# A change to a kernel

A Trainium2 kernel in raw Bass for eight cores. Each change is traced through the code before it is run; then its result is given, and at the end why.

## The inputs

From the reference program:

~~~python
kernel_name = 'mk_seq_postln_d1_jaxref_2048_572356'
def setup_inputs(seed: int = 0):
    np.random.seed(seed)
    _w = jnp.asarray
    def _L0_attn_setup():
        import jax, jax.numpy as jnp
        import numpy as np
        D_MODEL = 2048
        NHEAD = 16
        LN_EPS = 1e-05
        key = jax.random.key(seed)
        ks = jax.random.split(key, 6)
        scale = 1.0 / np.sqrt(D_MODEL)
        return {'x': jax.random.normal(ks[0], (4, 4096, D_MODEL), dtype=jnp.float32), 'Wq': jax.random.normal(ks[1], (D_MODEL, D_MODEL), dtype=jnp.float32) * scale, 'Wv': jax.random.normal(ks[2], (D_MODEL, D_MODEL), dtype=jnp.float32) * scale, 'Wg': jax.random.normal(ks[3], (D_MODEL, D_MODEL), dtype=jnp.float32) * scale, 'Wo': jax.random.normal(ks[4], (D_MODEL, D_MODEL), dtype=jnp.float32) * scale, 'beta': jnp.full((NHEAD,), -0.2, dtype=jnp.float32), 'ln_g': jnp.ones((D_MODEL,), dtype=jnp.float32), 'ln_b': jnp.zeros((D_MODEL,), dtype=jnp.float32)}
    _L0_attn_in = _L0_attn_setup()
    def _L0_ffn_setup():
        import jax, jax.numpy as jnp
        import numpy as np
        HIDDEN = 2048
        INTER = 8192
        BATCH, LOCAL_SEQ = (2, 4096)
        key = jax.random.key(seed)
        k1, k2, k3 = jax.random.split(key, 3)
        h_shard = jax.random.normal(k1, (BATCH, LOCAL_SEQ, HIDDEN), dtype=jnp.float32)
        w_gate_up = jax.random.normal(k2, (2 * INTER, HIDDEN), dtype=jnp.float32) * 0.02
        w_down = jax.random.normal(k3, (HIDDEN, INTER), dtype=jnp.float32) * 0.02
        return {'h_shard': h_shard, 'w_gate_up': w_gate_up, 'w_down': w_down}
    _L0_ffn_in = _L0_ffn_setup()
    _d = {
        "L0_attn_x": _L0_attn_in["x"],
        "L0_attn_Wq": _L0_attn_in["Wq"],
        "L0_attn_Wv": _L0_attn_in["Wv"],
        "L0_attn_Wg": _L0_attn_in["Wg"],
        "L0_attn_Wo": _L0_attn_in["Wo"],
        "L0_attn_beta": _L0_attn_in["beta"],
        "L0_attn_ln_g": _L0_attn_in["ln_g"],
        "L0_attn_ln_b": _L0_attn_in["ln_b"],
        "L0_ffn_w_gate_up": _L0_ffn_in["w_gate_up"],
        "L0_ffn_w_down": _L0_ffn_in["w_down"],
    }
    _x0 = _d["L0_attn_x"]
    _d["L0_attn_x"] = jax.random.normal(jax.random.fold_in(jax.random.key(seed), 1), (4, 2048, 2048), dtype=_x0.dtype)
    del _x0
    return _d
~~~

## The kernel

This version passes the check below. Parts that the changes do not touch are left out, as marked.

~~~python
import contextlib
import numpy as np
import concourse.bass as bass
import concourse.mybir as mybir
from concourse.bass_utils import run_bass_kernel_spmd
F32 = mybir.dt.float32
BF16 = mybir.dt.bfloat16
AF = mybir.ActivationFunctionType
ALU = mybir.AluOpType
AX = mybir.AxisListType
AP = bass.AP
D = 2048
TOK = 1024
INTER = 8192
H = 16
KT = D // 128
NCH = TOK // 128
NT = 512
NPAIR = INTER // 128
WP = 8
NW = NPAIR // WP
EPS = 1e-5
NPAN = 3 * KT - 4
RING = 8
GURING = 4
KB = 1024
def bank_of(g):
    return g if g < 8 else (g - 8) % 6
def panel_slot(i):
    return (4 + i) % RING
def panel_count(i):
    return (4 + i) // RING + (1 if panel_slot(i) >= 4 else 0)
def unit_of(u):
    return (u % 4, u // 4) if u < 8 else (u // 2, u % 2)
def pair_done(j):
    return 4 + j + 1 if j < 4 else 2 * j + 2
def build_program():
    nc = bass.Bass("TRN2", target_bir_lowering=False)
    dram = lambda n, sh: nc.dram_tensor(n, sh, F32, kind="ExternalInput").ap()
    x_t = dram("x_t", [128, KT * TOK])
    x_loc = dram("x_loc", [TOK, D])
    x_car = dram("x_car", [TOK, D])
    cflag = dram("cflag", [1, 1])
    wq0 = dram("wq0", [128, KT * 512])
    wpan = dram("wpan", [NPAN * 128, KT * 128])
    wo = dram("wo", [128, KT * D])
    wgu = dram("wgu", [NPAIR * 128, 2 * KT * 128])
    wd = dram("wd", [NW * 4 * 128, WP * 512])
    beta16 = dram("beta16", [1, H])
    lng_col = dram("lng_col", [128, KT])
    lnb_col = dram("lnb_col", [128, KT])
    out_loc = nc.dram_tensor("out_loc", [TOK, D], F32, kind="ExternalOutput").ap()
    es = contextlib.ExitStack()
    sem = lambda n: es.enter_context(nc.semaphore(n))
    small = lambda n, sh, dt: es.enter_context(nc.sbuf_tensor(n, sh, dt))
    arena = small("arena", [128, 192 * KB // 4], F32)
    base = nc.sbuf_base - 192 * KB
    RA, RB, RC, RD = base, base + 32 * KB, base + 64 * KB, base + 128 * KB
    at = lambda n, sh, dt, off: nc.alloc_sbuf_tensor_at(n, sh, dt, offset=off)
    act = at("act", [128, NCH * D], BF16, RA)
    xT = at("xT", [128, KT * TOK], BF16, RB)
    gu = at("gu", [128, GURING * 2 * D], BF16, RB)
    wo_s = at("wo_s", [128, KT * D], BF16, RC)
    xcar = at("xcar", [128, NCH * D], BF16, RC + 32 * KB)
    hbuf = at("hbuf", [128, 2 * WP * TOK], BF16, RC)
    wd_s = at("wd_s", [128, 4 * WP * 512], BF16, RC + 32 * KB)
    ring = at("ring", [128, RING * KT * 128], BF16, RD)
    gate = at("gate", [128, 8 * TOK], BF16, RD + 32 * KB)
    st = at("st", [128, TOK], F32, RD + 48 * KB)
    sq = at("sq", [128, TOK], F32, RD + 52 * KB)
    s1 = at("s1", [128, TOK], F32, RD + 56 * KB)
    s2 = at("s2", [128, TOK], F32, RD + 60 * KB)
    acc = at("acc", [128, NCH * D], F32, RD)
# ... lines 74 to 86 left out
    rcol = small("rcol", [128, NCH], F32)
# ... lines 88 to 90 left out
    epsc = small("epsc", [128, 1], F32)
# ... lines 92 to 98 left out
    P = [es.enter_context(nc.psum_tensor(f"p{i}", [128, 512], F32)) for i in range(8)]
    def act_k(k, n2=None):
        if n2 is None:
            return AP(act, k * 128, [[NCH * D, 128], [D, NCH], [1, 128]])
        return AP(act, n2 * 4 * D + k * 128, [[NCH * D, 128], [D, 4], [1, 128]])
    def as_chunks(t, width, off, n):
        return AP(t, off, [[width, 128], [128, n], [1, 128]])
    d_small = sem("d_small")
    d_st = [sem(f"d_st{i}") for i in range(9)]
    d_ring = [sem(f"d_ring{i}") for i in range(RING)]
    d_car, d_wo = sem("d_car"), sem("d_wo")
    d_xr = [sem(f"d_xr{i}") for i in range(NCH)]
    d_gu = [sem(f"d_gu{i}") for i in range(GURING)]
    d_wd = [sem(f"d_wd{i}") for i in range(5)]
    d_out = sem("d_out")
    s_grp, s_z, s_lst, s_wo = sem("s_grp"), sem("s_z"), sem("s_lst"), sem("s_wo")
    s_tr, s_gate, s_up, s_dn = sem("s_tr"), sem("s_gate"), sem("s_up"), sem("s_dn")
    s_iota, s_ident = sem("s_iota"), sem("s_ident")
    s_lam, s_ll, s_wexp, s_qev, s_col = sem("s_lam"), sem("s_ll"), sem("s_wexp"), sem("s_qev"), sem("s_col")
    s_sq, s_mu, s_std, s_aff, s_gsil = sem("s_sq"), sem("s_mu"), sem("s_std"), sem("s_aff"), sem("s_gsil")
    s_std2, s_xb, s_tev, s_fsil = sem("s_std2"), sem("s_xb"), sem("s_tev"), sem("s_fsil")
    s_fsq, s_fstd, s_on2 = sem("s_fsq"), sem("s_fstd"), sem("s_on2")
    s_x0, s_wmul, s_wred, s_e, s_scan = sem("s_x0"), sem("s_wmul"), sem("s_wred"), sem("s_e"), sem("s_scan")
    s_y, s_s1, s_s2, s_msq, s_var = sem("s_y"), sem("s_s1"), sem("s_s2"), sem("s_msq"), sem("s_var")
    s_rstd, s_ln1, s_ar, s_a, s_y2 = sem("s_rstd"), sem("s_ln1"), sem("s_ar"), sem("s_a"), sem("s_y2")
    s_wev, s_bn, s_mv, s_rs2, s_nm2 = sem("s_wev"), sem("s_bn"), sem("s_mv"), sem("s_rs2"), sem("s_nm2")
    s_accn, s_fh, s_dacc = sem("s_accn"), sem("s_fh"), sem("s_dacc")
    s_fsum, s_fmean, s_fvar = sem("s_fsum"), sem("s_fmean"), sem("s_fvar")
    s_frs, s_fnm, s_on1 = sem("s_frs"), sem("s_fnm"), sem("s_on1")
    PIECES = [(0, 1), (1, 2)] + [(k, k + 2) for k in range(2, KT, 2)]
    blk = es.enter_context(nc.Block())
    @blk.sync
    def _(sy):
        sy.dma_start(lam[:, :], AP(beta16.tensor, 0, [[0, 128], [1, H]])).then_inc(d_small, 16)
        sy.dma_start(cfl[:, :], AP(cflag.tensor, 0, [[0, 128], [1, 1]])).then_inc(d_small, 16)
        sy.dma_start(lng[:, :], lng_col).then_inc(d_small, 16)
        sy.dma_start(lnb[:, :], lnb_col).then_inc(d_small, 16)
        for ci in range(NCH):
            if ci < 4:
                sy.wait_ge(s_grp, 84 + 4 * ci)
            elif ci == 4:
                sy.wait_ge(s_y2, 12)
            elif ci == 5:
                sy.wait_ge(s_y2, 16)
            sy.dma_start(acc[:, ci * D:(ci + 1) * D],
                         x_loc[ci * 128:(ci + 1) * 128, :]).then_inc(d_xr[ci], 16)
        for ci in range(NCH):
            sy.wait_ge(s_on1, ci + 1)
            sy.dma_start(out_loc[ci * 128:(ci + 1) * 128, 0:D // 2],
                         acc[:, ci * D:ci * D + D // 2]).then_inc(d_out, 16)
            sy.wait_ge(s_on2, ci + 1)
            sy.dma_start(out_loc[ci * 128:(ci + 1) * 128, D // 2:D],
                         acc[:, ci * D + D // 2:(ci + 1) * D]).then_inc(d_out, 16)
        sy.wait_ge(d_out, 16 * 2 * NCH)
    @blk.gpsimd
    def _(g):
        def startup(i):
            k0, k1 = PIECES[i]
            g.dma_start(xT[:, k0 * TOK:k1 * TOK], x_t[:, k0 * TOK:k1 * TOK]).then_inc(d_st[i], 16)
            g.dma_start(ring[:, k0 * 512:k1 * 512], wq0[:, k0 * 512:k1 * 512]).then_inc(d_st[i], 16)
        def panel(i):
            s = panel_slot(i)
            if i >= 8:
                g.wait_ge(s_grp, 8 + 2 * (i - 8) + 2)
            elif i >= 4:
                g.wait_ge(s_grp, 8)
            g.dma_start(ring[:, s * D:(s + 1) * D],
                        wpan[i * 128:(i + 1) * 128, :]).then_inc(d_ring[s], 16)
        def carry(c):
            g.dma_start(xcar[:, c * D:(c + 1) * D],
                        x_car[c * 128:(c + 1) * 128, :]).then_inc(d_car, 16)
        startup(0)
        startup(1)
        g.iota(rcol[:, :], [[-128, NCH]], base=TOK - 1, channel_multiplier=-1,
               allow_small_or_imprecise_dtypes=True)
        g.memset(epsc[:, :], EPS).then_inc(s_iota, 1)
        for i in range(2, 9):
            startup(i)
        g.memset(ones[:, :], 1.0)
        g.memset(ident[:, :], 1.0).then_inc(s_iota, 1)
        g.wait_ge(s_iota, 2)
        g.affine_select(ident[:, :], ident[:, :], [[1, 128]], ALU.is_equal, 0.0,
                        base=0, channel_multiplier=-1).then_inc(s_ident, 1)
        for i in range(4):
            panel(i)
        for c in range(4):
            carry(c)
        panel(4)
        panel(5)
        for c in range(4, NCH):
            carry(c)
        for i in range(6, 12):
            panel(i)
        for i in range(12, NPAN):
            panel(i)
            if i % 2 == 0:
                k = (i - 12) // 2
                if k == 8:
                    g.wait_ge(s_z, 1)
                g.dma_start(wo_s[:, k * D:(k + 1) * D], wo[:, k * D:(k + 1) * D]).then_inc(d_wo, 16)
        g.wait_ge(s_grp, 96)
        for j in range(NPAIR):
            if j >= GURING:
                g.wait_ge(s_up, pair_done(j - GURING))
            g.dma_start(gu[:, (j % GURING) * 2 * D:(j % GURING + 1) * 2 * D],
                        wgu[j * 128:(j + 1) * 128, :]).then_inc(d_gu[j % GURING], 16)
            if j >= WP and j % 2 == 0:
                si = (j - WP) // 2
                if si == 0:
                    g.wait_ge(s_wo, 32)
                if si >= 4:
                    g.wait_ge(s_dn, 8 * (si - 4) + 8)
                g.dma_start(wd_s[:, (si % 4) * WP * 512:(si % 4 + 1) * WP * 512],
                            wd[si * 128:(si + 1) * 128, :]).then_inc(d_wd[si % 4], 16)
        for n in (0, 1, 3, 2):
            si = 4 * (NW - 1) + n
            if n < 3:
                g.wait_ge(s_dn, 8 * (si - 4) + 8)
                g.dma_start(wd_s[:, n * WP * 512:(n + 1) * WP * 512],
                            wd[si * 128:(si + 1) * 128, :]).then_inc(d_wd[n], 16)
            else:
                g.wait_ge(s_up, pair_done(60))
                g.dma_start(gu[:, 0:WP * 512],
                            wd[si * 128:(si + 1) * 128, :]).then_inc(d_wd[4], 16)
    @blk.tensor
    def _(t):
        for i, (k0, k1) in enumerate(PIECES):
            t.wait_ge(d_st[i], 32)
            for k in range(k0, k1):
                for g in range(8):
                    p, n2 = g // 2, g % 2
                    mm = t.matmul(P[g][:, :],
                                  ring[:, k * 512 + p * 128:k * 512 + (p + 1) * 128],
                                  xT[:, k * TOK + n2 * NT:k * TOK + (n2 + 1) * NT],
                                  start=(k == 0), stop=(k == KT - 1))
                    if k == KT - 1:
                        mm.then_inc(s_grp, 1)
        def panel_group(i, g, n2):
            s = panel_slot(i)
            for k in range(KT):
                mm = t.matmul(P[bank_of(g)][:, :],
                              ring[:, s * D + k * 128:s * D + (k + 1) * 128],
                              xT[:, k * TOK + n2 * NT:k * TOK + (n2 + 1) * NT],
                              start=(k == 0), stop=(k == KT - 1))
            mm.then_inc(s_grp, 1)
        def bank_free(g):
            old = g - 8 if g < 14 else g - 6
            if old < 32:
                t.wait_ge(s_qev, old + 1)
            elif old < 64:
                t.wait_ge(s_scan, 2 * ((old - 32) // 2) + (2 if old % 2 == 0 else 1))
            else:
                t.wait_ge(s_gsil, old - 64 + 1)
        for i in range(12):
            if i == 11:
                t.wait_ge(d_car, 16 * NCH)
                t.wait_ge(s_wred, 1)
                t.wait_ge(s_qev, 7)
                for dt in range(KT):
                    for c in range(NCH):
                        mm = t.matmul(P[6][:, dt * H:(dt + 1) * H],
                                      xcar[:, c * D + dt * 128:c * D + (dt + 1) * 128],
                                      wred[:, c * H:(c + 1) * H],
                                      start=(c == 0), stop=(c == NCH - 1))
                mm.then_inc(s_z, 1)
            t.wait_ge(d_ring[panel_slot(i)], 16 * panel_count(i))
            for n2 in range(2):
                g = 8 + 2 * i + n2
                bank_free(g)
                panel_group(i, g, n2)
        for h in range(H):
            i = 12 + h
            t.wait_ge(d_ring[panel_slot(i)], 16 * panel_count(i))
            for e in range(2):
                g = 32 + 2 * h + e
                bank_free(g)
                if e == 1:
                    t.wait_ge(s_col, h + 1)
                panel_group(i, g, 1 - e)
        for dt in range(KT):
            i = 28 + dt
            t.wait_ge(d_ring[panel_slot(i)], 16 * panel_count(i))
            for e in range(2):
                g = 64 + 2 * dt + e
                bank_free(g)
                if dt == 0 and e == 1:
                    t.wait_ge(s_col, H + 1)
                panel_group(i, g, 1 - e)
            if dt in (1, 2):
                f = dt - 1
                if f == 0:
                    t.wait_ge(s_iota, 2)
                    t.wait_ge(s_qev, 8)
                    t.wait_ge(s_e, 1)
                    t.wait_ge(s_s1, H)
                    t.wait_ge(s_s2, H - 1)
# ... lines 295 to 298 left out
                t.matmul(P[7][:, :], ones[:, :], s2[:, f * NT:(f + 1) * NT],
                         start=True, stop=True).then_inc(s_lst, 1)
        def wo_mm(ci, n, k):
            return t.matmul(P[(4 * ci + n) % 6][:, :],
                            act[:, ci * D + k * 128:ci * D + (k + 1) * 128],
                            wo_s[:, k * D + n * 512:k * D + (n + 1) * 512],
                            start=(k == 0), stop=(k == KT - 1))
        def transposes(c):
            for hf in range(2):
# ... lines 308 to 315 left out
                for j in range(8):
                    off = (c % 2) * D + (hf * 8 + j) * 128
                    mm = t.transpose(tb[:, j * 128:(j + 1) * 128], xb[:, off:off + 128], ident[:, :])
                mm.then_inc(s_tr, 1)
        t.wait_ge(d_wo, 16 * KT)
        for n in range(4):
            t.wait_ge(s_gsil, [29, 30, 31, 32][n])
            for k in range(KT - 1):
                t.wait_ge(s_y2, k + 1)
                wo_mm(0, n, k)
        t.wait_ge(s_y2, KT)
        for n in range(4):
            wo_mm(0, n, KT - 1).then_inc(s_wo, 1)
        for ci in range(1, NCH):
            for n in range(4):
                idx = 4 * ci + n
                if idx >= 6:
                    t.wait_ge(s_wev, idx - 5)
                for k in range(KT):
                    mm = wo_mm(ci, n, k)
                mm.then_inc(s_wo, 1)
            transposes(ci - 1)
        def unit(u):
# ... lines 339 to 350 left out
            for k in range(KT):
                mm = t.matmul(gb[:, :], gu[:, off + k * 128:off + (k + 1) * 128],
                              AP(act, n2 * 4 * D + k * 128, [[NCH * D, 128], [D, 4], [1, 128]]),
                              start=(k == 0), stop=(k == KT - 1))
            mm.then_inc(s_gate, 1)
            if u < 2:
                t.wait_ge(s_wev, 27 + u)
            else:
                t.wait_ge(s_fh, u - 1)
            for k in range(KT):
                mm = t.matmul(ub[:, :], gu[:, off + D + k * 128:off + D + (k + 1) * 128],
                              AP(act, n2 * 4 * D + k * 128, [[NCH * D, 128], [D, 4], [1, 128]]),
                              start=(k == 0), stop=(k == KT - 1))
            mm.then_inc(s_up, 1)
        def down_mm(w, q, ci, kk, rhs):
            hoff = (w % 2) * WP * TOK + kk * TOK + ci * 128
            return t.matmul(P[4 + q % 4][:, :], hbuf[:, hoff:hoff + 128], rhs,
                            start=(kk == 0), stop=(kk == WP - 1))
        for w in range(NW):
            for jj in range(WP):
# ... lines 371 to 377 left out
                for pc in range(4 * jj, 4 * jj + 4):
# ... lines 379 to 390 left out
                    for kk in range(WP):
                        off = n * WP * 512 + kk * 512
                        mm = down_mm(w - 1, q, ci, kk, wd_s[:, off:off + 512])
                    mm.then_inc(s_dn, 1)
        w = NW - 1
        def last_rhs(n, kk):
            if n == 3:
                return gu[:, kk * 512:(kk + 1) * 512]
            return wd_s[:, n * WP * 512 + kk * 512:n * WP * 512 + (kk + 1) * 512]
        for ci in range(NCH):
            for n in range(4):
                q = 32 * w + 4 * ci + n
                if ci == 0:
                    t.wait_ge(d_wd[4 if n == 3 else n], 16 if n == 3 else 16 * NW)
                if q == 32 * w:
                    t.wait_ge(s_fh, 16 * NW)
                t.wait_ge(s_dacc, q - 3)
                for kk in range(WP):
                    mm = down_mm(w, q, ci, kk, last_rhs(n, kk))
                mm.then_inc(s_dn, 1)
    @blk.scalar
    def _(sc):
        sc.wait_ge(d_small, 64)
        sc.activation(lam[:, :], lam[:, :], AF.Sigmoid).then_inc(s_lam, 1)
        sc.wait_ge(s_lam, 1)
        sc.activation(ll[:, :], lam[:, :], AF.Ln).then_inc(s_ll, 1)
        sc.wait_ge(s_wmul, 1)
        sc.activation(wr[:, :], wr[:, :], AF.Exp).then_inc(s_wexp, 1)
        for g in range(32):
            dt, n2 = g // 2, g % 2
            sc.wait_ge(s_grp, g + 1)
            sc.activation(act_k(dt, n2), as_chunks(P[bank_of(g)], 512, 0, 4), AF.Copy).then_inc(s_qev, 1)
        def column(h):
            if h == 0:
                sc.wait_ge(s_grp, 31)
                sc.wait_ge(s_e, 1)
            else:
                sc.wait_ge(s_grp, 32 + 2 * h)
            col = AP(xT, 0, [[KT * TOK, 128], [TOK, KT]])
            src = ecol[:, h * KT:(h + 1) * KT] if h < H else x0s[:, :]
            sc.activation(col, src, AF.Copy).then_inc(s_col, 1)
        def square(h):
            sc.wait_ge(s_y, h + 1)
            if h >= 2:
                sc.wait_ge(s_s2, h - 1)
            dst = s2 if h == 0 else sq
            sc.activation(as_chunks(dst, TOK, 0, NCH), act_k(h), AF.Square).then_inc(s_sq, 1)
        for h in range(H):
            column(h)
# ... lines 440 to 444 left out
        def silu(dt):
            for e in range(2):
                gi, n2 = 2 * dt + e, 1 - e
                if dt >= 8:
                    sc.wait_ge(s_y2, dt - 7)
                sc.wait_ge(s_grp, 64 + gi + 1)
                off = (dt % 8) * TOK + n2 * NT
                sc.activation(gate[:, off:off + NT], P[bank_of(64 + gi)][:, :],
                              AF.Silu).then_inc(s_gsil, 1)
        def mean_and_std(f):
            sl = slice(f * NT, (f + 1) * NT)
            sc.wait_ge(s_lst, f + 1)
            sc.activation(s1[:, sl], P[6][:, :], AF.Copy, scale=1.0 / D).then_inc(s_mu, 1)
            sc.wait_ge(s_var, f + 1)
            sc.activation(s2[:, sl], s2[:, sl], AF.Sqrt, bias=epsc[:, 0:1]).then_inc(s_std, 1)
        def affine(k):
            sc.wait_ge(s_a, k + 1)
            if k >= 2:
                sc.wait_ge(s_y2, k - 1)
            dst = st if k % 2 == 0 else sq
            sc.activation(dst[:, :], atmp[:, (k % 2) * TOK:(k % 2 + 1) * TOK], AF.Identity,
                          scale=lng[:, k:k + 1], bias=lnb[:, k:k + 1]).then_inc(s_aff, 1)
        sc.wait_ge(s_iota, 1)
        silu(0)
        silu(1)
# ... lines 470 to 477 left out
        def ln2(c):
            m = (c % 2) * 2
            sc.wait_ge(s_mv, c + 1)
            sc.activation(rn[:, m:m + 1], mv[:, m + 1:m + 2], AF.Sqrt,
                          bias=epsc[:, 0:1]).then_inc(s_std2, 1)
            sc.wait_ge(s_nm2, c + 1)
            if c >= 2:
                sc.wait_ge(s_tr, 2 * (c - 2) + 2)
            sc.activation(xb[:, (c % 2) * D:(c % 2 + 1) * D], acc[:, c * D:(c + 1) * D], AF.Identity,
                          scale=rn[:, m:m + 1], bias=rn[:, m + 1:m + 2]).then_inc(s_xb, 1)
        def transposed(c):
            for hf in range(2):
                sc.wait_ge(s_tr, 2 * c + hf + 1)
                sc.activation(act[:, c * D + hf * 1024:c * D + (hf + 1) * 1024],
                              P[6 + hf][:, :].bitcast(BF16), AF.Copy).then_inc(s_tev, 1)
        def ffn_silu(u):
            sc.wait_ge(s_gate, u + 1)
            if u >= 2:
                sc.wait_ge(s_fh, u - 1)
            sc.activation(sil[:, (u % 2) * NT:(u % 2 + 1) * NT], P[u % 2][:, :],
                          AF.Silu).then_inc(s_fsil, 1)
        for c in range(NCH):
            ln2(c)
            if c < NCH - 1:
                sc.wait_ge(s_wo, 4 * (c + 1))
                transposed(c)
        ffn_silu(0)
# ... lines 505 to 508 left out
        for ci in range(NCH):
# ... lines 510 to 521 left out
            sc.activation(fr[:, 2 * m:2 * m + 1], fv[:, m:m + 1], AF.Sqrt, scale=-1.0,
                          bias=epsc[:, 0:1]).then_inc(s_fstd, 1)
            sc.wait_ge(s_fnm, ci + 1)
            sl = slice(ci * D + D // 2, (ci + 1) * D)
            sc.activation(acc[:, sl], acc[:, sl], AF.Identity, scale=fr[:, 2 * m:2 * m + 1],
                          bias=fr[:, 2 * m + 1:2 * m + 2]).then_inc(s_on2, 1)
    @blk.vector
    def _(v):
        v.wait_ge(s_ll, 1)
        v.wait_ge(s_iota, 1)
        for c in range(NCH):
            op = v.tensor_scalar_mul(wr[:, c * H:(c + 1) * H], ll[:, :], rcol[:, c:c + 1])
        op.then_inc(s_wmul, 1)
        v.wait_ge(s_wexp, 1)
        v.tensor_scalar_mul(wred[:, :], wr[:, :], cfl[:, 0:1]).then_inc(s_wred, 1)
        for i in range(9):
            v.wait_ge(d_st[i], 32)
        v.tensor_copy(x0s[:, :], AP(xT, 0, [[KT * TOK, 128], [TOK, KT]])).then_inc(s_x0, 1)
        v.wait_ge(s_x0, 1)
        v.wait_ge(s_z, 1)
        for h in range(H):
            op = v.scalar_tensor_tensor(ecol[:, h * KT:(h + 1) * KT],
                                        AP(P[6], h, [[512, 128], [H, KT]]), lam[:, h:h + 1],
                                        x0s[:, :], ALU.mult, ALU.add)
        op.then_inc(s_e, 1)
        v.wait_ge(s_qev, 32)
        for h in range(H):
            decay = AP(lam, h, [[H, 128], [0, NT]])
            v.wait_ge(s_grp, 32 + 2 * h + 2)
            if h:
                v.wait_ge(s_y, h)
            v.tensor_tensor_scan(st[:, 0:NT], decay, P[bank_of(32 + 2 * h + 1)][:, :], 0.0,
                                 ALU.mult, ALU.add).then_inc(s_scan, 1)
            v.wait_ge(s_scan, 2 * h + 1)
            v.tensor_tensor_scan(st[:, NT:TOK], decay, P[bank_of(32 + 2 * h)][:, :],
                                 st[:, NT - 1:NT], ALU.mult, ALU.add).then_inc(s_scan, 1)
            v.wait_ge(s_scan, 2 * h + 2)
            v.tensor_mul(act_k(h), act_k(h), as_chunks(st, TOK, 0, NCH)).then_inc(s_y, 1)
            v.wait_ge(s_y, h + 1)
            if h == 0:
                v.tensor_copy(as_chunks(s1, TOK, 0, NCH), act_k(h)).then_inc(s_s1, 1)
            else:
                v.wait_ge(s_s1, h)
                v.tensor_add(as_chunks(s1, TOK, 0, NCH), as_chunks(s1, TOK, 0, NCH),
                             act_k(h)).then_inc(s_s1, 1)
            if h >= 2:
                v.wait_ge(s_sq, h)
# ... lines 569 to 574 left out
        for f in range(2):
            sl = slice(f * NT, (f + 1) * NT)
            v.wait_ge(s_mu, f + 1)
            v.tensor_mul(st[:, sl], s1[:, sl], s1[:, sl]).then_inc(s_msq, 1)
            v.wait_ge(s_msq, f + 1)
            v.scalar_tensor_tensor(s2[:, sl], P[7][:, :], 1.0 / D, st[:, sl],
                                   ALU.mult, ALU.subtract).then_inc(s_var, 1)
            v.wait_ge(s_std, f + 1)
            v.reciprocal(s2[:, sl], s2[:, sl]).then_inc(s_rstd, 1)
            v.wait_ge(s_rstd, f + 1)
            v.scalar_tensor_tensor(s1[:, sl], s1[:, sl], -1.0, s2[:, sl],
                                   ALU.mult, ALU.mult).then_inc(s_ln1, 1)
        v.wait_ge(s_ln1, 2)
        def normalise(k):
            if k >= 2:
                v.wait_ge(s_aff, k - 1)
            a = as_chunks(atmp, 2 * TOK, (k % 2) * TOK, NCH)
            v.tensor_mul(a, act_k(k), as_chunks(s2, TOK, 0, NCH)).then_inc(s_ar, 1)
            v.wait_ge(s_ar, k + 1)
            v.tensor_add(a, a, as_chunks(s1, TOK, 0, NCH)).then_inc(s_a, 1)
        normalise(0)
        for k in range(KT):
            if k + 1 < KT:
                normalise(k + 1)
            v.wait_ge(s_aff, k + 1)
            v.wait_ge(s_gsil, 2 * k + 2)
            src = st if k % 2 == 0 else sq
            v.tensor_mul(act_k(k), as_chunks(src, TOK, 0, NCH),
                         as_chunks(gate, 8 * TOK, (k % 8) * TOK, NCH)).then_inc(s_y2, 1)
        for ci in range(NCH):
            m = ci % 2
            v.wait_ge(d_xr[ci], 16)
            for n in range(4):
                idx = 4 * ci + n
                sl = acc[:, ci * D + n * 512:ci * D + (n + 1) * 512]
                v.wait_ge(s_wo, idx + 1)
                v.tensor_add(sl, P[idx % 6][:, :], sl).then_inc(s_wev, 1)
                v.wait_ge(s_wev, idx + 1)
                v.bn_stats(bns[:, m * 24 + n * 6:m * 24 + n * 6 + 6], sl).then_inc(s_bn, 1)
            v.wait_ge(s_bn, 4 * ci + 4)
            if ci >= 2:
# ... lines 616 to 624 left out
            v.tensor_scalar(acc[:, ci * D:(ci + 1) * D], acc[:, ci * D:(ci + 1) * D],
                            rn[:, 2 * m:2 * m + 1], rn[:, 2 * m + 1:2 * m + 2],
                            ALU.mult, ALU.add).then_inc(s_accn, 1)
        def down_sum(q, old, ci, n, **kw):
            sl = acc[:, ci * D + n * 512:ci * D + (n + 1) * 512]
            v.wait_ge(s_dn, q + 1)
            if q < 32:
                v.wait_ge(s_accn, NCH)
            else:
                v.wait_ge(s_dacc, old + 1)
            if kw:
                v.scalar_tensor_tensor(sl, P[4 + q % 4][:, :], 1.0, sl, ALU.mult, ALU.add,
                                       **kw).then_inc(s_dacc, 1)
            else:
                v.tensor_add(sl, sl, P[4 + q % 4][:, :]).then_inc(s_dacc, 1)
        for w in range(NW):
            for jj in range(WP):
                for e in range(2):
# ... lines 643 to 646 left out
                    if u == 0:
                        v.wait_ge(s_wo, 32)
                    v.wait_ge(s_up, u + 1)
                    v.wait_ge(s_fsil, u + 1)
# ... lines 651 to 658 left out
        for ci in range(NCH):
# ... lines 660 to 686 left out
_NC_CACHE = {}
def _get_nc():
    if "nc" not in _NC_CACHE:
        _NC_CACHE["nc"] = build_program()
    return _NC_CACHE["nc"]
def _panels(w, width):
    K, N = w.shape
    return w.reshape(K // 128, 128, N // width, width).transpose(2, 1, 0, 3).reshape(
        (N // width) * 128, (K // 128) * width)
def make_in_maps(x, wq, wv, wg, wo, wgu_t, wd_t, beta, lng, lnb):
    wq0 = np.ascontiguousarray(_panels(wq[:, 0:512], 512))
    wpan = np.ascontiguousarray(np.concatenate(
        [_panels(wq[:, 512:], 128), _panels(wv, 128), _panels(wg, 128)], axis=0))
    wo_p = np.ascontiguousarray(wo.reshape(KT, 128, D).transpose(1, 0, 2).reshape(128, KT * D))
    gate_p = _panels(wgu_t[:, 0:INTER], 128)
    up_p = _panels(wgu_t[:, INTER:], 128)
    wgu = np.ascontiguousarray(np.concatenate([gate_p, up_p], axis=1))
    wd = np.ascontiguousarray(
        wd_t.reshape(NW, WP, 128, 4, 512).transpose(0, 3, 2, 1, 4).reshape(NW * 4 * 128, WP * 512))
    in_maps = []
    for core in range(8):
        b, half = core // 2, core % 2
        xl = np.ascontiguousarray(x[b, half * TOK:(half + 1) * TOK])
        in_maps.append({
            "x_loc": xl,
            "x_t": np.ascontiguousarray(xl.reshape(TOK, KT, 128).transpose(2, 1, 0).reshape(128, KT * TOK)),
            "x_car": np.ascontiguousarray(x[b, 0:TOK]),
            "cflag": np.array([[1.0 if half == 1 else 0.0]], dtype=np.float32),
            "wq0": wq0, "wpan": wpan, "wo": wo_p, "wgu": wgu, "wd": wd,
            "beta16": beta, "lng_col": lng, "lnb_col": lnb,
        })
    return in_maps
def kernel(L0_attn_x, L0_attn_Wq, L0_attn_Wv, L0_attn_Wg, L0_attn_Wo,
           L0_attn_beta, L0_attn_ln_g, L0_attn_ln_b,
           L0_ffn_w_gate_up, L0_ffn_w_down):
    B, S, _ = L0_attn_x.shape
# ... lines 723 to 731 left out
    for core in range(8):
# ... lines 733 to 736 left out
~~~

## The check

Each version is built for the chip and then run in the instruction-level simulator with its race detector on. The run must end, and the outputs must be finite and agree with the reference within bounds. A version can fail by a data race, a semaphore race, a deadlock, NaN or inf, wrong values, a read of memory that it has not written, or a refusal by the build. The simulator fills memory that was never written with NaN and refuses most reads of bytes that still belong to an earlier tile.

## Change 1, to the kernel above

~~~diff
--- before.py
+++ after.py
@@ -20,16 +20,20 @@
 WP = 8
 NW = NPAIR // WP
 EPS = 1e-5
-NPAN = 3 * KT - 4
+NPAN = 3 * KT - 8
 RING = 8
 GURING = 4
 KB = 1024
+BLOCKS = [(0, 3), (3, 8), (8, 16)]
+SIDE0 = [[(0, 1), (1, 3)], [(3, 5), (5, 7), (7, 8)], [(8, 10), (10, 12), (12, 14), (14, 15), (15, 16)]]
+def sum_count(b, side, g):
+    return g // 2 + 1 + 4 * side if b == 0 else 8 + 16 * (b - 1) + 8 * side + g + 1
 def bank_of(g):
-    return g if g < 8 else (g - 8) % 6
+    return g % 6
 def panel_slot(i):
-    return (4 + i) % RING
+    return i % RING
 def panel_count(i):
-    return (4 + i) // RING + (1 if panel_slot(i) >= 4 else 0)
+    return i // RING + 1
 def unit_of(u):
     return (u % 4, u // 4) if u < 8 else (u // 2, u % 2)
 def pair_done(j):
@@ -42,6 +46,7 @@
     x_car = dram("x_car", [TOK, D])
     cflag = dram("cflag", [1, 1])
     wq0 = dram("wq0", [128, KT * 512])
+    wq1 = dram("wq1", [128, KT * 512])
     wpan = dram("wpan", [NPAN * 128, KT * 128])
     wo = dram("wo", [128, KT * D])
     wgu = dram("wgu", [NPAIR * 128, 2 * KT * 128])
@@ -65,6 +70,7 @@
     hbuf = at("hbuf", [128, 2 * WP * TOK], BF16, RC)
     wd_s = at("wd_s", [128, 4 * WP * 512], BF16, RC + 32 * KB)
     ring = at("ring", [128, RING * KT * 128], BF16, RD)
+    part = at("part", [128, 16 * NT], F32, RD + 32 * KB)
     gate = at("gate", [128, 8 * TOK], BF16, RD + 32 * KB)
     st = at("st", [128, TOK], F32, RD + 48 * KB)
     sq = at("sq", [128, TOK], F32, RD + 52 * KB)
@@ -104,20 +110,23 @@
     def as_chunks(t, width, off, n):
         return AP(t, off, [[width, 128], [128, n], [1, 128]])
     d_small = sem("d_small")
-    d_st = [sem(f"d_st{i}") for i in range(9)]
+    d_st = [[sem(f"d_st{b}_{i}") for i in range(len(p))] for b, p in enumerate(SIDE0)]
+    d_w1 = [sem(f"d_w1_{b}") for b in range(3)]
     d_ring = [sem(f"d_ring{i}") for i in range(RING)]
     d_car, d_wo = sem("d_car"), sem("d_wo")
     d_xr = [sem(f"d_xr{i}") for i in range(NCH)]
     d_gu = [sem(f"d_gu{i}") for i in range(GURING)]
     d_wd = [sem(f"d_wd{i}") for i in range(5)]
     d_out = sem("d_out")
-    s_grp, s_z, s_lst, s_wo = sem("s_grp"), sem("s_z"), sem("s_lst"), sem("s_wo")
+    s_st, s_grp, s_z, s_lst, s_wo = sem("s_st"), sem("s_grp"), sem("s_z"), sem("s_lst"), sem("s_wo")
     s_tr, s_gate, s_up, s_dn = sem("s_tr"), sem("s_gate"), sem("s_up"), sem("s_dn")
     s_iota, s_ident = sem("s_iota"), sem("s_ident")
+    s_pact = sem("s_pact")
     s_lam, s_ll, s_wexp, s_qev, s_col = sem("s_lam"), sem("s_ll"), sem("s_wexp"), sem("s_qev"), sem("s_col")
     s_sq, s_mu, s_std, s_aff, s_gsil = sem("s_sq"), sem("s_mu"), sem("s_std"), sem("s_aff"), sem("s_gsil")
     s_std2, s_xb, s_tev, s_fsil = sem("s_std2"), sem("s_xb"), sem("s_tev"), sem("s_fsil")
     s_fsq, s_fstd, s_on2 = sem("s_fsq"), sem("s_fstd"), sem("s_on2")
+    s_pdve = sem("s_pdve")
     s_x0, s_wmul, s_wred, s_e, s_scan = sem("s_x0"), sem("s_wmul"), sem("s_wred"), sem("s_e"), sem("s_scan")
     s_y, s_s1, s_s2, s_msq, s_var = sem("s_y"), sem("s_s1"), sem("s_s2"), sem("s_msq"), sem("s_var")
     s_rstd, s_ln1, s_ar, s_a, s_y2 = sem("s_rstd"), sem("s_ln1"), sem("s_ar"), sem("s_a"), sem("s_y2")
@@ -125,7 +134,6 @@
     s_accn, s_fh, s_dacc = sem("s_accn"), sem("s_fh"), sem("s_dacc")
     s_fsum, s_fmean, s_fvar = sem("s_fsum"), sem("s_fmean"), sem("s_fvar")
     s_frs, s_fnm, s_on1 = sem("s_frs"), sem("s_fnm"), sem("s_on1")
-    PIECES = [(0, 1), (1, 2)] + [(k, k + 2) for k in range(2, KT, 2)]
     blk = es.enter_context(nc.Block())
     @blk.sync
     def _(sy):
@@ -135,7 +143,7 @@
         sy.dma_start(lnb[:, :], lnb_col).then_inc(d_small, 16)
         for ci in range(NCH):
             if ci < 4:
-                sy.wait_ge(s_grp, 84 + 4 * ci)
+                sy.wait_ge(s_grp, 68 + 4 * ci)
             elif ci == 4:
                 sy.wait_ge(s_y2, 12)
             elif ci == 5:
@@ -152,28 +160,34 @@
         sy.wait_ge(d_out, 16 * 2 * NCH)
     @blk.gpsimd
     def _(g):
-        def startup(i):
-            k0, k1 = PIECES[i]
-            g.dma_start(xT[:, k0 * TOK:k1 * TOK], x_t[:, k0 * TOK:k1 * TOK]).then_inc(d_st[i], 16)
-            g.dma_start(ring[:, k0 * 512:k1 * 512], wq0[:, k0 * 512:k1 * 512]).then_inc(d_st[i], 16)
+        def startup(b, i):
+            k0, k1 = SIDE0[b][i]
+            g.dma_start(xT[:, k0 * TOK:k1 * TOK], x_t[:, k0 * TOK:k1 * TOK]).then_inc(d_st[b][i], 16)
+            g.dma_start(ring[:, k0 * 512:k1 * 512], wq0[:, k0 * 512:k1 * 512]).then_inc(d_st[b][i], 16)
+        def other_side(b):
+            k0, k1 = BLOCKS[b]
+            off = KT * 512
+            g.dma_start(ring[:, off + k0 * 512:off + k1 * 512],
+                        wq1[:, k0 * 512:k1 * 512]).then_inc(d_w1[b], 16)
         def panel(i):
             s = panel_slot(i)
             if i >= 8:
-                g.wait_ge(s_grp, 8 + 2 * (i - 8) + 2)
-            elif i >= 4:
-                g.wait_ge(s_grp, 8)
+                g.wait_ge(s_grp, 2 * (i - 8) + 2)
+            else:
+                g.wait_ge(s_st, 40 if i < 4 else 48)
             g.dma_start(ring[:, s * D:(s + 1) * D],
                         wpan[i * 128:(i + 1) * 128, :]).then_inc(d_ring[s], 16)
         def carry(c):
             g.dma_start(xcar[:, c * D:(c + 1) * D],
                         x_car[c * 128:(c + 1) * 128, :]).then_inc(d_car, 16)
-        startup(0)
-        startup(1)
-        g.iota(rcol[:, :], [[-128, NCH]], base=TOK - 1, channel_multiplier=-1,
-               allow_small_or_imprecise_dtypes=True)
-        g.memset(epsc[:, :], EPS).then_inc(s_iota, 1)
-        for i in range(2, 9):
-            startup(i)
+        for b in range(3):
+            for i in range(len(SIDE0[b])):
+                startup(b, i)
+            other_side(b)
+            if b == 0:
+                g.iota(rcol[:, :], [[-128, NCH]], base=TOK - 1, channel_multiplier=-1,
+                       allow_small_or_imprecise_dtypes=True)
+                g.memset(epsc[:, :], EPS).then_inc(s_iota, 1)
         g.memset(ones[:, :], 1.0)
         g.memset(ident[:, :], 1.0).then_inc(s_iota, 1)
         g.wait_ge(s_iota, 2)
@@ -183,20 +197,18 @@
             panel(i)
         for c in range(4):
             carry(c)
-        panel(4)
-        panel(5)
+        for i in range(4, 8):
+            panel(i)
         for c in range(4, NCH):
             carry(c)
-        for i in range(6, 12):
-            panel(i)
-        for i in range(12, NPAN):
+        for i in range(8, NPAN):
             panel(i)
             if i % 2 == 0:
-                k = (i - 12) // 2
+                k = (i - 8) // 2
                 if k == 8:
                     g.wait_ge(s_z, 1)
                 g.dma_start(wo_s[:, k * D:(k + 1) * D], wo[:, k * D:(k + 1) * D]).then_inc(d_wo, 16)
-        g.wait_ge(s_grp, 96)
+        g.wait_ge(s_grp, 80)
         for j in range(NPAIR):
             if j >= GURING:
                 g.wait_ge(s_up, pair_done(j - GURING))
@@ -222,17 +234,36 @@
                             wd[si * 128:(si + 1) * 128, :]).then_inc(d_wd[4], 16)
     @blk.tensor
     def _(t):
-        for i, (k0, k1) in enumerate(PIECES):
-            t.wait_ge(d_st[i], 32)
-            for k in range(k0, k1):
-                for g in range(8):
-                    p, n2 = g // 2, g % 2
-                    mm = t.matmul(P[g][:, :],
-                                  ring[:, k * 512 + p * 128:k * 512 + (p + 1) * 128],
-                                  xT[:, k * TOK + n2 * NT:k * TOK + (n2 + 1) * NT],
-                                  start=(k == 0), stop=(k == KT - 1))
-                    if k == KT - 1:
-                        mm.then_inc(s_grp, 1)
+        def startup_mm(b, side, g, k):
+            p, n2 = g // 2, g % 2
+            off = side * KT * 512 + k * 512 + p * 128
+            return t.matmul(P[g][:, :], ring[:, off:off + 128],
+                            xT[:, k * TOK + n2 * NT:k * TOK + (n2 + 1) * NT],
+                            start=(k == BLOCKS[b][0]), stop=(k == BLOCKS[b][1] - 1))
+        def startup_bank(b, side, g):
+            if side == 0 and b == 0:
+                return
+            b0, side0 = (b, 0) if side else (b - 1, 1)
+            if b0 == 0 and g % 2:
+                t.wait_ge(s_pact, g // 2 + 1 + 4 * side0)
+            else:
+                t.wait_ge(s_pdve, sum_count(b0, side0, g))
+        for b in range(3):
+            for i, (k0, k1) in enumerate(SIDE0[b]):
+                t.wait_ge(d_st[b][i], 32)
+                for k in range(k0, k1):
+                    for g in range(8):
+                        if k == BLOCKS[b][0]:
+                            startup_bank(b, 0, g)
+                        mm = startup_mm(b, 0, g, k)
+                        if k == BLOCKS[b][1] - 1:
+                            mm.then_inc(s_st, 1)
+            t.wait_ge(d_w1[b], 16)
+            for g in range(8):
+                startup_bank(b, 1, g)
+                for k in range(BLOCKS[b][0], BLOCKS[b][1]):
+                    mm = startup_mm(b, 1, g, k)
+                mm.then_inc(s_st, 1)
         def panel_group(i, g, n2):
             s = panel_slot(i)
             for k in range(KT):
@@ -242,18 +273,20 @@
                               start=(k == 0), stop=(k == KT - 1))
             mm.then_inc(s_grp, 1)
         def bank_free(g):
-            old = g - 8 if g < 14 else g - 6
-            if old < 32:
+            old = g - 6
+            if old < 0:
+                t.wait_ge(s_pdve, sum_count(2, 1, g))
+            elif old < 16:
                 t.wait_ge(s_qev, old + 1)
-            elif old < 64:
-                t.wait_ge(s_scan, 2 * ((old - 32) // 2) + (2 if old % 2 == 0 else 1))
-            else:
-                t.wait_ge(s_gsil, old - 64 + 1)
-        for i in range(12):
-            if i == 11:
+            elif old < 48:
+                t.wait_ge(s_scan, 2 * ((old - 16) // 2) + (2 if old % 2 == 0 else 1))
+            else:
+                t.wait_ge(s_gsil, old - 48 + 1)
+        for i in range(8):
+            if i == 7:
                 t.wait_ge(d_car, 16 * NCH)
                 t.wait_ge(s_wred, 1)
-                t.wait_ge(s_qev, 7)
+                t.wait_ge(s_pdve, sum_count(2, 1, 6))
                 for dt in range(KT):
                     for c in range(NCH):
                         mm = t.matmul(P[6][:, dt * H:(dt + 1) * H],
@@ -263,23 +296,23 @@
                 mm.then_inc(s_z, 1)
             t.wait_ge(d_ring[panel_slot(i)], 16 * panel_count(i))
             for n2 in range(2):
-                g = 8 + 2 * i + n2
+                g = 2 * i + n2
                 bank_free(g)
                 panel_group(i, g, n2)
         for h in range(H):
-            i = 12 + h
+            i = 8 + h
             t.wait_ge(d_ring[panel_slot(i)], 16 * panel_count(i))
             for e in range(2):
-                g = 32 + 2 * h + e
+                g = 16 + 2 * h + e
                 bank_free(g)
                 if e == 1:
                     t.wait_ge(s_col, h + 1)
                 panel_group(i, g, 1 - e)
         for dt in range(KT):
-            i = 28 + dt
+            i = 24 + dt
             t.wait_ge(d_ring[panel_slot(i)], 16 * panel_count(i))
             for e in range(2):
-                g = 64 + 2 * dt + e
+                g = 48 + 2 * dt + e
                 bank_free(g)
                 if dt == 0 and e == 1:
                     t.wait_ge(s_col, H + 1)
@@ -288,7 +321,7 @@
                 f = dt - 1
                 if f == 0:
                     t.wait_ge(s_iota, 2)
-                    t.wait_ge(s_qev, 8)
+                    t.wait_ge(s_pdve, sum_count(2, 1, 7))
                     t.wait_ge(s_e, 1)
                     t.wait_ge(s_s1, H)
                     t.wait_ge(s_s2, H - 1)
@@ -414,18 +447,23 @@
         sc.activation(lam[:, :], lam[:, :], AF.Sigmoid).then_inc(s_lam, 1)
         sc.wait_ge(s_lam, 1)
         sc.activation(ll[:, :], lam[:, :], AF.Ln).then_inc(s_ll, 1)
+        for side in range(2):
+            for g in range(1, 8, 2):
+                sc.wait_ge(s_st, 8 * side + g + 1)
+                sc.activation(part[:, (8 * side + g) * NT:(8 * side + g + 1) * NT], P[g][:, :],
+                              AF.Copy).then_inc(s_pact, 1)
         sc.wait_ge(s_wmul, 1)
         sc.activation(wr[:, :], wr[:, :], AF.Exp).then_inc(s_wexp, 1)
-        for g in range(32):
-            dt, n2 = g // 2, g % 2
+        for g in range(16):
+            dt, n2 = 8 + g // 2, g % 2
             sc.wait_ge(s_grp, g + 1)
             sc.activation(act_k(dt, n2), as_chunks(P[bank_of(g)], 512, 0, 4), AF.Copy).then_inc(s_qev, 1)
         def column(h):
             if h == 0:
-                sc.wait_ge(s_grp, 31)
+                sc.wait_ge(s_grp, 15)
                 sc.wait_ge(s_e, 1)
             else:
-                sc.wait_ge(s_grp, 32 + 2 * h)
+                sc.wait_ge(s_grp, 16 + 2 * h)
             col = AP(xT, 0, [[KT * TOK, 128], [TOK, KT]])
             src = ecol[:, h * KT:(h + 1) * KT] if h < H else x0s[:, :]
             sc.activation(col, src, AF.Copy).then_inc(s_col, 1)
@@ -447,9 +485,9 @@
                 gi, n2 = 2 * dt + e, 1 - e
                 if dt >= 8:
                     sc.wait_ge(s_y2, dt - 7)
-                sc.wait_ge(s_grp, 64 + gi + 1)
+                sc.wait_ge(s_grp, 48 + gi + 1)
                 off = (dt % 8) * TOK + n2 * NT
-                sc.activation(gate[:, off:off + NT], P[bank_of(64 + gi)][:, :],
+                sc.activation(gate[:, off:off + NT], P[bank_of(48 + gi)][:, :],
                               AF.Silu).then_inc(s_gsil, 1)
         def mean_and_std(f):
             sl = slice(f * NT, (f + 1) * NT)
@@ -527,6 +565,11 @@
                           bias=fr[:, 2 * m + 1:2 * m + 2]).then_inc(s_on2, 1)
     @blk.vector
     def _(v):
+        for side in range(2):
+            for g in range(0, 8, 2):
+                v.wait_ge(s_st, 8 * side + g + 1)
+                v.tensor_copy(part[:, (8 * side + g) * NT:(8 * side + g + 1) * NT],
+                              P[g][:, :]).then_inc(s_pdve, 1)
         v.wait_ge(s_ll, 1)
         v.wait_ge(s_iota, 1)
         for c in range(NCH):
@@ -534,8 +577,25 @@
         op.then_inc(s_wmul, 1)
         v.wait_ge(s_wexp, 1)
         v.tensor_scalar_mul(wred[:, :], wr[:, :], cfl[:, 0:1]).then_inc(s_wred, 1)
-        for i in range(9):
-            v.wait_ge(d_st[i], 32)
+        for b in range(1, 3):
+            for side in range(2):
+                for g in range(8):
+                    idx = 8 * side + g
+                    sl = part[:, idx * NT:(idx + 1) * NT]
+                    v.wait_ge(s_st, 16 * b + idx + 1)
+                    if b == 1:
+                        if g % 2:
+                            v.wait_ge(s_pact, 4 * side + g // 2 + 1)
+                        else:
+                            v.wait_ge(s_pdve, sum_count(0, side, g))
+                        v.tensor_add(sl, P[g][:, :], sl).then_inc(s_pdve, 1)
+                    else:
+                        v.wait_ge(s_pdve, sum_count(1, side, g))
+                        v.tensor_add(act_k(4 * side + g // 2, g % 2), as_chunks(P[g], NT, 0, 4),
+                                     as_chunks(part, 16 * NT, idx * NT, 4)).then_inc(s_pdve, 1)
+        for d in d_st:
+            for piece in d:
+                v.wait_ge(piece, 32)
         v.tensor_copy(x0s[:, :], AP(xT, 0, [[KT * TOK, 128], [TOK, KT]])).then_inc(s_x0, 1)
         v.wait_ge(s_x0, 1)
         v.wait_ge(s_z, 1)
@@ -544,16 +604,17 @@
                                         AP(P[6], h, [[512, 128], [H, KT]]), lam[:, h:h + 1],
                                         x0s[:, :], ALU.mult, ALU.add)
         op.then_inc(s_e, 1)
-        v.wait_ge(s_qev, 32)
+        v.wait_ge(s_qev, 16)
+        v.wait_ge(s_pdve, sum_count(2, 1, 7))
         for h in range(H):
             decay = AP(lam, h, [[H, 128], [0, NT]])
-            v.wait_ge(s_grp, 32 + 2 * h + 2)
+            v.wait_ge(s_grp, 16 + 2 * h + 2)
             if h:
                 v.wait_ge(s_y, h)
-            v.tensor_tensor_scan(st[:, 0:NT], decay, P[bank_of(32 + 2 * h + 1)][:, :], 0.0,
+            v.tensor_tensor_scan(st[:, 0:NT], decay, P[bank_of(16 + 2 * h + 1)][:, :], 0.0,
                                  ALU.mult, ALU.add).then_inc(s_scan, 1)
             v.wait_ge(s_scan, 2 * h + 1)
-            v.tensor_tensor_scan(st[:, NT:TOK], decay, P[bank_of(32 + 2 * h)][:, :],
+            v.tensor_tensor_scan(st[:, NT:TOK], decay, P[bank_of(16 + 2 * h)][:, :],
                                  st[:, NT - 1:NT], ALU.mult, ALU.add).then_inc(s_scan, 1)
             v.wait_ge(s_scan, 2 * h + 2)
             v.tensor_mul(act_k(h), act_k(h), as_chunks(st, TOK, 0, NCH)).then_inc(s_y, 1)
@@ -695,8 +756,9 @@
         (N // width) * 128, (K // 128) * width)
 def make_in_maps(x, wq, wv, wg, wo, wgu_t, wd_t, beta, lng, lnb):
     wq0 = np.ascontiguousarray(_panels(wq[:, 0:512], 512))
+    wq1 = np.ascontiguousarray(_panels(wq[:, 512:1024], 512))
     wpan = np.ascontiguousarray(np.concatenate(
-        [_panels(wq[:, 512:], 128), _panels(wv, 128), _panels(wg, 128)], axis=0))
+        [_panels(wq[:, 1024:], 128), _panels(wv, 128), _panels(wg, 128)], axis=0))
     wo_p = np.ascontiguousarray(wo.reshape(KT, 128, D).transpose(1, 0, 2).reshape(128, KT * D))
     gate_p = _panels(wgu_t[:, 0:INTER], 128)
     up_p = _panels(wgu_t[:, INTER:], 128)
@@ -712,7 +774,7 @@
             "x_t": np.ascontiguousarray(xl.reshape(TOK, KT, 128).transpose(2, 1, 0).reshape(128, KT * TOK)),
             "x_car": np.ascontiguousarray(x[b, 0:TOK]),
             "cflag": np.array([[1.0 if half == 1 else 0.0]], dtype=np.float32),
-            "wq0": wq0, "wpan": wpan, "wo": wo_p, "wgu": wgu, "wd": wd,
+            "wq0": wq0, "wq1": wq1, "wpan": wpan, "wo": wo_p, "wgu": wgu, "wd": wd,
             "beta16": beta, "lng_col": lng, "lnb_col": lnb,
         })
     return in_maps
~~~

### Trace

1. Hunks in order.
- Constants: NPAN 44→40; BLOCKS, SIDE0, `sum_count`; `bank_of` becomes `g % 6`; `panel_slot` `i % RING`; `panel_count` `i // RING + 1`.
- DRAM `wq1`; SBUF `part`, 32 KB at RD+32K; semaphores `d_st[b][i]`, `d_w1`, `s_st`, `s_pact`, `s_pdve`; PIECES removed.
- Sync: `s_grp` thresholds 68+4ci. GpSimd: startup in three blocks, panels gated on `s_st` 40/48 or `s_grp`, final wait 80.
- Tensor: `startup_mm` and `startup_bank` on P[0..7]; group numbers start at 0; `bank_free` rewritten; carry matmul at i==7.
- Scalar: copies to `part`; 16 Q evacuations; indices shifted. Vector: `part` copies, sums, x0 waits moved, scan indices shifted. Host: `wq1`, shorter `wpan`.

2. Semaphore counts at startup. PE increments `s_st` in the order b, side, g: block 0 gives 1..16, block 1 gives 17..32, block 2 gives 33..48. Vector waits `16*b + idx + 1`, which matches. `s_pdve`: block 0 increments only for even g (1..8), block 1 for all (9..24), block 2 (25..40). `sum_count(0,1,6)` = 3+1+4 = 8; `sum_count(1,0,0)` = 9; `sum_count(2,1,7)` = 40. Each threshold equals its own producer's position, with only Vector incrementing.

3. Are startup banks reused before evacuation? Block 0 side 1, g=3: `s_pact >= 2`, the second Scalar copy, which is g=3. Block 1 side 0, g=3: `s_pact >= 6`, side 1 g=3. Block 1 side 1, g=3: `sum_count(1,0,3)` = 12. Block 2 side 0, g=7: `sum_count(1,1,7)` = 24. Each names the last reader of that bank. In side 0 the wait sits at the first k of the block, before `start`.

4. Can the startup cycle on itself? Vector copies block 0, then needs `s_ll` and `s_iota` 1, then `s_wexp`. Scalar does lam, ll, its eight copies (needing `s_st` 16 at most), then waits `s_wmul`. PE reaches `s_st` 16 with side-0 copies only, and Vector's wr work needs no further PE progress. Block 0's DMAs are issued before the epsc memset and depend on nothing. No cycle.

5. `part` bytes: 16*512*4 = 32 KB, RD+32K to RD+64K, the arena end exactly. It aliases gate, st, sq, s1, s2. Its last read is Vector's sum number 40. Vector waits `s_pdve` 40 before the scans, so st and s1 follow. Scalar's first s2 write waits `s_y` 1, later still. Silu waits `s_grp` 49, which PE reaches only past `s_scan` waits. Closed. First writes to `part`: idx even by Vector, odd by Scalar, and block 1 waits `s_pact` 4*side+g//2+1 for odd ones.

6. Operands of the block 2 sum: P[g] as 4x128 fp32 from PSUM, `part` as 4x128 fp32 from SBUF, output act bf16 in SBUF. One PSUM input, which the Trainium skill allows for VectorE. act tile 4*side+g//2 for sides 0 and 1 gives tiles 0..7; Scalar writes `8 + g // 2`, tiles 8..15. wpan starts at column 1024, so Q panels are 0..7, V 8..23, gate 24..39. Names and counts agree: 8+16+16 = 40.

7. Ring: wq0 fills elements 0..8191 (slots 0-3), last read at `s_st` 40; wq1 fills slots 4-7, last read at 48. Panel i>=8 reuses the slot of panel i-8, whose groups end at count 2(i-8)+2. `panel_count(8)` = 2. Sync's acc chunk 0 covers slots 0 and 1, last panels 32 and 33, count 68; chunk 3 needs panels 38 and 39, count 80. All match.

8. Column of xT for h=0: `s_grp` 15 covers g=14, the last Q group with n2=0. For h=1, `s_grp` 18 covers V head 0's e=1. Fine. wo_s k=8 sits over xcar and waits `s_z`, and the carry DMAs precede panel 8 on the queue. P[6] waits count 39, P[7] count 40.

9. Panel banks: g=0..5 waits `sum_count(2,1,g)`; g=6 waits `s_qev` 1; g=22 has old 16, `s_scan` 2; g=23 has old 17, `s_scan` 1, matching the order of the scans; g=54 has old 48, `s_gsil` 1. All right within the panel phase.

10. What reads the bank rotation without being changed? The output projection:
`t.wait_ge(s_gsil, [29, 30, 31, 32][n])` followed by `wo_mm(0, n, k)` into `P[(4 * ci + n) % 6]`, banks 0..3. Before the change, gate group gi had g = 64+gi and bank (56+gi) % 6: gi 28, 29, 30, 31 sat in banks 0, 1, 2, 3, exactly the list. Now g = 48+gi and the bank is gi % 6: gi 28→4, 29→5, 30→0, 31→1, 26→2, 27→3.

11. So n=0 writes P[0], whose last gate group is gi=30, read by the silu that raises `s_gsil` to 31; the wait asks for 29. n=1 writes P[1], holding gi=31, needing 32; the wait asks for 30. n=2 and n=3 are over-guarded.

12. Does another wait close it? `d_wo` full: its last issue follows panel 38, gated on `s_grp` 62, nothing about gi=30. PE's last `bank_free(79)` has old 73, `s_gsil` 26. For k=0, `s_y2 >= 1` needs only gsil 8. By the end of n=0, `s_y2` 15 implies `s_gsil` 30, still short of 31, and of 32 for n=1. Nothing orders them.

13. How near in time? silu(14) waits `s_y2` 7 and silu(15) waits `s_y2` 8. After gi=28, `s_gsil` is 29 and PE issues `start=True` into P[0] at once, if `s_grp` 80 work is done, while Scalar still has gi=29 before reading P[0]. With Vector as the slow party, PE overwrites unread gate values or meets Scalar in that bank. The Trainium skill says same bank and quadrant access by TensorE write and ScalarE read is a collision, and that VectorE's multiplies would get wrong gates.

14. Remaining: the partly omitted `transposes` and `unit` use banks not decided by the printed lines, and are not needed. idx 4 and 5 use banks 4 and 5 after `s_gsil` 32 was waited for, so they are safe.

15. Ranking: startup traces clean; the one fault is the stale `s_gsil` list after the rotation moved by two. It would be expected to surface as an unordered PSUM access, PE write on P[0] against ScalarE's silu read, before wrong values could be compared.

Verdict before the run: it fails with a data race (chance of passing: 4 in 100).

### Result

The version failed with a data race.

~~~text
PsumBankConflict: PSUM bank conflict (core 0): Activation READ(p0) and the earlier PE WRITE(p0) both use PSUM bank 0, partitions 0-31, and nothing orders them: the earlier instruction is PE instruction #1671 and engine Activation is only synchronized with PE instructions through #1652.
Prior Instruction I-2314 :  PE Matmult out=[dt.float32@p0_set:[[512, 128], [1, 512]]] in=[dt.bfloat16@wo_s_46_set+4096:[[32768, 128], [1, 512]], dt.bfloat16@act_43_set+256:[[16384, 128], [1, 128]]] start_tensor_calc=False stop_tensor_calc=False tile_size=(128, 128) tile_position=(0, 0) 
Current Instruction I-10173 : ACT Activation out=[dt.bfloat16@gate_52_set+7680:[[8192, 128], [1, 512]]] in=[dt.float32@p0_set:[[512, 128], [1, 512]], 0, 1, 0] func=ActivationFunctionType.Silu  update:S[s_gsil]++1
~~~

## Trying a fix

Steps 10 to 12 found it. Activation's Silu read of p0 stores at `gate` 7680, group gi=30; the PE Matmult, with `act` offset 256, is `wo_mm(0, 0, 2)`. The list must ask 31 for bank 0 and 32 for bank 1; banks 2 and 3 are then covered.

~~~diff
--- before.py
+++ after.py
@@ -353,5 +353,5 @@
         t.wait_ge(d_wo, 16 * KT)
         for n in range(4):
-            t.wait_ge(s_gsil, [29, 30, 31, 32][n])
+            t.wait_ge(s_gsil, [31, 32, 32, 32][n])
             for k in range(KT - 1):
                 t.wait_ge(s_y2, k + 1)
~~~

Scalar raises `s_gsil` in group order, so 31 covers the last read of P[0] and 32 that of P[1] and every other rotated bank. No cycle arises: silu 15 waits for `s_y2` 8 and finished gate groups, and affine(15) ahead of it on Scalar for `s_a` 16 and `s_y2` 14, none of them behind the output projection. Startup counts, ring slots and `acc` thresholds recount cleanly. The remaining risk is a later fault this stop hid, or one in left-out lines. Chance of passing: 93 in 100.

The patched version passed the check.

The pass confirms that the first two raised thresholds order the projection after the gate reads of P[0] and P[1]; no run tested either entry alone, and the patched version was not run on a chip. The patch cures the fault. The last two entries hold nothing further, since n=1 has already waited for 32. It gives up the projection's start at `s_gsil` 29, which was never safe after the change. No other printed place needs mending.

## Why change 1 failed

The deciding rule, from the message and the Trainium skill, is that two engines touching one PSUM bank and quadrant need an ordering. Before the change, gi 28 to 31 sat in banks 0 to 3 (`(56+gi) % 6`), so the hand-written list named each bank's last reader exactly. A run of the failing version on the chip could give wrong values: the projection can overwrite unread gate values, or collide with the ScalarE read, which the skill says mostly returns wrong data (not run).

The trace in hindsight. Steps 10 to 13 decided it: they recomputed the gate banks, set `[29, 30, 31, 32]` against them, and found no other wait that orders PE's P[0] write after gi=30. The result settles step 12's "Nothing orders them" for P[0]. The unordered write to P[1] is the same list's second entry, which no message shows.

One slip: step 5's "Vector's sum number 40" is the 32nd sum; 40 is the `s_pdve` count, since the first 8 increments are copies. Step 5's list of aliases also leaves out `acc`, whose chunks 4 to 7 lie on `part` but are loaded only after `s_y2` 12. The closure there still holds. Step 13's last clause, wrong gates for VectorE's multiplies, is an inference about this kernel and not something the skill states.

Step 14 says that the printed lines do not decide the banks of `transposes` and `unit`, which is too strong: `transposed` reads `P[6 + hf]` and `ffn_silu` reads `P[u % 2]`, and only the bank of the up group is not printed. It left both open; the patched version's pass, with this list as its sole difference, met no checker fault there.

To carry over. When a change renumbers matmul groups or alters the bank rotation, recompute every hard-coded semaphore threshold in a later phase that reuses those banks, including lines the diff leaves untouched, by naming the last reader of each bank and the count it raises.
